# A change to a kernel

A Trainium2 kernel in Tile for eight cores. Each change is traced through the code before it is run; then its result is given, and at the end why.

## The inputs

From the reference program:

~~~python
kernel_name = 'mk_adaln_d1_jaxref_r4_884b7f'
~~~

The reference program's inputs, by name, type and shape, before any split over the cores:

~~~text
L0_attn_x: bfloat16 [2, 1024, 512]
L0_attn_Wq: bfloat16 [512, 2048]
L0_attn_Wk: bfloat16 [512, 512]
L0_attn_Wv: bfloat16 [512, 512]
L0_attn_Wo: bfloat16 [2048, 512]
L0_ffn_w_gate_up: bfloat16 [4096, 512]
L0_ffn_w_proj: bfloat16 [512, 2048]
L0_c: bfloat16 [2, 512]
L0_wmod: bfloat16 [512, 3072]
~~~

## The kernel

This version passes the check below.

~~~python
import ml_dtypes
import numpy as np
import concourse.bass as bass
import concourse.tile as tile
from concourse import mybir
BF = mybir.dt.bfloat16
F32 = mybir.dt.float32
AF = mybir.ActivationFunctionType
ALU = mybir.AluOpType
AX = mybir.AxisListType
EIGHT = ("core_a", "core_b", "hbm")
GROUPS = [list(range(8))]
S = 1024
def input_shard_spec():
    return {
        "L0_attn_x": (None, EIGHT, None),
        "L0_attn_Wq": (None, EIGHT),
        "L0_attn_Wk": (None, EIGHT),
        "L0_attn_Wv": (None, EIGHT),
        "L0_ffn_w_gate_up": (EIGHT, None),
        "L0_ffn_w_proj": (None, EIGHT),
        "L0_wmod": (None, EIGHT),
    }
def _tables():
    half = 32
    inv = 1.0 / 10000.0 ** (np.arange(half, dtype=np.float32) / half)
    ang = np.arange(S, dtype=np.float32)[:, None] * inv[None, :].astype(np.float32)
    cos = np.cos(ang).T
    sin = np.sin(ang).T
    c = np.tile(cos, (4, 1))
    s = np.concatenate([-sin, sin, -sin, sin], axis=0)
    ident = np.eye(128, dtype=np.float32)
    perm = ident[:, np.arange(128) ^ 32]
    cst = np.concatenate([ident, perm], axis=1)
    rope = np.concatenate([c, s], axis=1)
    return cst.astype(ml_dtypes.bfloat16), rope.astype(ml_dtypes.bfloat16)
class Steps:
    def __init__(self):
        self.now = 0
        self.due = []
    def later(self, delay, fn, rank=1):
        self.due.append((self.now + delay, rank, fn))
    def tick(self):
        self.now += 1
        run = [(k, f) for t, k, f in self.due if t <= self.now]
        self.due = [d for d in self.due if d[0] > self.now]
        for _, f in sorted(run, key=lambda d: d[0]):
            f()
    def drain(self):
        while self.due:
            self.tick()
def kernel(tc, ins, outs):
    nc = tc.nc
    x, wq, wk, wv, wo = (ins["L0_attn_" + n] for n in ("x", "Wq", "Wk", "Wv", "Wo"))
    wgu, wpr, cin, wmod = (ins[n] for n in ("L0_ffn_w_gate_up", "L0_ffn_w_proj", "L0_c", "L0_wmod"))
    out = outs[0]
    cst_np, rope_np = _tables()
    cst_d = nc.inline_tensor(cst_np, name="cst_tab")
    rope_d = nc.inline_tensor(rope_np, name="rope_tab")
    V, A, G, T = nc.vector, nc.scalar, nc.gpsimd, nc.tensor
    SYNC = mybir.DependencyInfo(mybir.DependencyClass.Sync, mybir.DependencyReason.DATA)
    st = Steps()
    later = st.later
    with (
        tc.sbuf_pool(name="const", bufs=1) as cp,
        tc.sbuf_pool(name="work", bufs=2) as wp,
        tc.sbuf_pool(name="pw", bufs=4) as pw,
        tc.psum_pool(name="ps_o", bufs=2) as ps_o,
        tc.psum_pool(name="ps_g", bufs=2) as ps_g,
    ):
        s_cm = tc.psum_pool(name="ps_s", bufs=2)
        ps_s = s_cm.__enter__()
        def gbank(dt=F32, shape=(128, 512)):
            return ps_g.tile(list(shape), dt, name="g", tag="g")
        def ctile(shape, dt, name):
            return cp.tile(shape, dt, name=name)
        xs = [ctile([128, 512], BF, f"xs{b}") for b in range(2)]
        cst = ctile([128, 256], BF, "cst")
        c8 = ctile([8, 128], BF, "c8")
        wqkv = ctile([128, 4, 448], BF, "wqkv")
        rope = ctile([128, 2, S], BF, "rope")
        wo_sb = ctile([128, 16, 512], BF, "wo_sb")
        zmine = [ctile([128, 512], BF, f"zm{b}") for b in range(2)]
        zall = [ctile([128, 8, 512], BF, f"za{b}") for b in range(2)]
        mmine = ctile([128, 12], BF, "mmine")
        mall = ctile([128, 8, 12], BF, "mall")
        wg_a = ctile([128, 8, 4, 512], BF, "wg_a")
        wp_a = ctile([128, 8, 2, 512], BF, "wp_a")
        ot = [ctile([128, 8, 256], BF, f"ot{b}") for b in range(2)]
        at = [ctile([128, 8, 256], BF, f"at{b}") for b in range(2)]
        ones = ctile([128, 128], BF, "ones")
        okall = ctile([128, 8, 2], BF, "okall")
        tokall = ctile([128, 8, 4], BF, "tokall")
        neghalf = ctile([128, 1], F32, "neghalf")
        qT = [[ctile([128, 2, 512], BF, f"qT{b}{h}") for h in range(2)] for b in range(2)]
        kz = [[ctile([128, 512], BF, f"kz{b}{h}") for h in range(2)] for b in range(2)]
        v1 = [[ctile([128, 4, 65], BF, f"v1{b}{h}") for h in range(2)] for b in range(2)]
        mod = ctile([128, 24, 2], F32, "mod")
        gbc = ctile([128, 2, 2, 512], BF, "gbc")
        wb = [ctile([128, 4, 448], BF, f"wb{b}") for b in range(2)]
        ident, perm = cst[:, 0:128], cst[:, 128:256]
        early_cm = tc.sbuf_pool(name="early", bufs=1)
        ep = early_cm.__enter__()
        wm = ep.tile([128, 4, 384], BF, name="wm")
        wg_in = ep.tile([128, 4, 512], BF, name="wg_in")
        wp_in = ctile([128, 4, 256], BF, "wp_in")
        wg_m = ep.tile([128, 4, 512], BF, name="wg_m")
        wp_m = ctile([128, 2, 512], BF, "wp_m")
        shared = [t[:] for t in (*zall, mall, wg_a, wp_a, okall, tokall, *at)]
        with (
            tc.manual_schedule(),
            tc.collective(replica_groups=GROUPS, shared_outs=shared, sems=19) as cc,
        ):
            sem = iter(cc.sems)
            def exchange(dst, src, block=False, **pat):
                s_ = next(sem)
                inc = cc.remote_dma_broadcast_einops(dst, src, remote_sem=s_, **pat)
                return cc.wait_inc(s_, inc, acquire=[dst], block_collective=block)
            nc.sync.dma_start(out=xs[0][:], in_=x[0])
            nc.scalar.dma_start(out=c8[:], in_=cin[:, :].rearrange("b (k p) -> (b k) p", p=128))
            nc.scalar.dma_start(out=cst[:, 0:128], in_=cst_d[:, 0:128])
            nc.sync.dma_start(out=wm[:], in_=wmod[:, :].rearrange("(k p) n -> p k n", p=128))
            nc.scalar.dma_start(out=wg_in[:], in_=wgu[:, :].rearrange("(t p) d -> p t d", p=128))
            nc.sync.dma_start(out=xs[1][:], in_=x[1])
            nc.sync.dma_start(out=wqkv[:, :, 0:256], in_=wq[:, :].rearrange("(k p) n -> p k n", p=128))
            nc.scalar.dma_start(out=wqkv[:, :, 256:320], in_=wk[:, :].rearrange("(k p) n -> p k n", p=128))
            nc.sync.dma_start(out=wqkv[:, :, 320:384], in_=wk[:, :].rearrange("(k p) n -> p k n", p=128))
            nc.scalar.dma_start(out=wqkv[:, :, 384:448], in_=wv[:, :].rearrange("(k p) n -> p k n", p=128))
            zero = ctile([128, 128], BF, "zero")
            V.memset(zero[:], 0.0)
            G.memset(neghalf[:], -0.5)
            G.memset(ones[:], 1.0)
            for b in range(2):
                for h in range(2):
                    G.memset(v1[b][h][:, :, 64:65], 1.0)
            sel = ctile([128, 2], BF, "sel")
            G.memset(sel[:], 0.0)
            G.memset(sel[0:64, 0:1], 1.0)
            G.memset(sel[64:128, 1:2], 1.0)
            def warm(n):
                w_ = ps_o.tile([128, 512], F32, name="warm", tag="o")
                for _ in range(n):
                    T.matmul(w_[:], lhsT=zero[:], rhs=zero[:].unsqueeze(1).broadcast_to([128, 4, 128]), start=True, stop=True)
            def rstd(var_ap, mul, eps, name):
                ve = wp.tile([128, 1], F32, name="ve_" + name, tag="ve")
                V.tensor_scalar(out=ve[:], in0=var_ap, scalar1=mul, scalar2=eps, op0=ALU.mult, op1=ALU.add)
                rs = wp.tile([128, 1], F32, name="rs_" + name, tag="rs")
                G.tensor_tensor(out=rs[:], in0=ve[:], in1=neghalf[:], op=ALU.pow)
                return rs
            def ln_stats(src, name):
                s6 = wp.tile([128, 6], F32, name="st_" + name, tag="st")
                V.bn_stats(out=s6[:], in_=src)
                mv = wp.tile([128, 2], F32, name="mv_" + name, tag="mv")
                V.bn_aggr(out=mv[:], in_=s6[:])
                return mv, rstd(mv[:, 1:2], 1.0, 1e-5, name)
            def ln_apply(src, dst, mv, rs):
                return V.tensor_scalar(out=dst, in0=src, scalar1=mv[:, 0:1], scalar2=rs[:], op0=ALU.subtract, op1=ALU.mult)
            def transpose4(src_chunks):
                pt = gbank(BF, (128, 4, 128))
                for i, s_ in enumerate(src_chunks):
                    T.transpose(pt[:, i, :], s_, ident)
                return pt
            v3 = lambda a: a.rearrange("p (g e) -> p g e", e=64)
            def quant(src, n, name, pool_):
                ng = n // 64
                sc = wp.tile([128, 4 * ng], F32, name="sc" + name, tag="sc")
                scb = ctile([128, 4 * ng], BF, "scb" + name)
                th = ctile([128, 4 * ng], F32, "th" + name)
                dst = pool_.tile([128, 4, n], BF, name="q" + name)
                ab = [pool_.tile([128, n], BF, name="ab" + name, tag="ab" + name, bufs=4) for t in range(4)]
                sg = [pool_.tile([128, n], BF, name="sg" + name, tag="sg" + name, bufs=4) for t in range(4)]
                def red(t0, t1):
                    V.tensor_reduce(out=sc[:, t0 * ng:t1 * ng], in_=src[:, t0:t1, :].rearrange("p t (g e) -> p (t g) e", e=64),
                                    axis=AX.X, op=ALU.add, apply_absolute_value=True)
                def scales(t0=0, t1=4):
                    w = slice(t0 * ng, t1 * ng)
                    V.tensor_scalar(out=scb[:, w], in0=sc[:, w], scalar1=1.0 / 64.0, scalar2=1e-8, op0=ALU.mult, op1=ALU.max)
                    V.tensor_scalar(out=th[:, w], in0=scb[:, w], scalar1=0.501953125, scalar2=None, op0=ALU.mult)
                def act(t):
                    A.activation(ab[t][:], src[:, t, :], AF.Abs)
                    A.activation(sg[t][:], src[:, t, :], AF.Sign)
                def pool(t):
                    bc = lambda a: a[:, t * ng:(t + 1) * ng].unsqueeze(2).broadcast_to([128, ng, 64])
                    G.tensor_tensor(out=v3(sg[t][:]), in0=v3(sg[t][:]), in1=bc(scb[:]), op=ALU.mult)
                    G.tensor_tensor(out=v3(ab[t][:]), in0=v3(ab[t][:]), in1=bc(th[:]), op=ALU.subtract)
                def fin(t):
                    V.scalar_tensor_tensor(out=dst[:, t, :], in0=ab[t][:], scalar=0.0, in1=sg[t][:], op0=ALU.is_gt, op1=ALU.mult)
                return red, scales, act, pool, fin, dst
            g_red, g_scales, g_act, g_pool, g_fin, qg = quant(wg_in, 512, "g", ep)
            def flip(q_, c, dst):
                pt = transpose4([q_[:, t, c * 128:(c + 1) * 128] for t in range(4)])
                later(1, lambda: A.copy(dst[:, c, :], pt[:].rearrange("p a b -> p (a b)")))
            zt = [wp.tile([128, 512], BF, name=f"z{b}", tag="z") for b in range(2)]
            warm(10)
            m0 = ln_stats(xs[0][:], "a0")
            ln_apply(xs[0][:], zt[0][:], *m0)
            cps = ps_o.tile([128, 8], BF, name="cps", tag="o")
            T.transpose(cps[:], c8[:], ident[0:8, 0:8])
            pt = transpose4([zt[0][:, i * 128:(i + 1) * 128] for i in range(4)])
            ct = ctile([128, 8], BF, "ct")
            V.tensor_copy(ct[:], cps[:])
            cth = ctile([128, 8], F32, "cth")
            A.activation(cth[:], ct[:], AF.Tanh, scale=0.5)
            V.tensor_copy(zmine[0][:], pt[:].rearrange("p a b -> p (a b)"))
            exchange(zall[0][:], zmine[0][:], repeat="R p f -> S p R f")
            cs1 = ctile([128, 8], F32, "cs1")
            V.scalar_tensor_tensor(out=cs1[:], in0=cth[:], scalar=1.0, in1=ct[:], op0=ALU.add, op1=ALU.mult)
            csil = ctile([128, 2, 4], BF, "csil")
            V.tensor_scalar(out=csil[:].rearrange("p b k -> p (b k)"), in0=cs1[:], scalar1=0.5, scalar2=None, op0=ALU.mult)
            warm(2)
            mps = ps_o.tile([128, 3, 2], F32, name="mps", tag="o")
            for i in range(3):
                for k in range(4):
                    T.matmul(mps[:, i, :], lhsT=wm[:, k, i * 128:(i + 1) * 128], rhs=csil[:, :, k], start=(k == 0), stop=(k == 3))
            mflat = mps[:].rearrange("p a b -> p (a b)")
            V.tensor_copy(mmine[:, 0:6], mflat)
            m_done = V.tensor_tensor(out=mmine[:, 6:12], in0=mflat, in1=mmine[:, 0:6], op=ALU.subtract)
            exchange(mall[:], mmine[:], repeat="R p f -> S p R f")
            m1 = ln_stats(xs[1][:], "a1")
            warm(13)
            g_red(0, 2)
            ln_apply(xs[1][:], zt[1][:], *m1)
            g_scales(0, 2)
            pt1 = transpose4([zt[1][:, i * 128:(i + 1) * 128] for i in range(4)])
            for t in range(3):
                g_act(t)
            g_pool(0)
            g_pool(1)
            z1_done = A.copy(zmine[1][:], pt1[:].rearrange("p a b -> p (a b)"))
            warm(3)
            def after(dma, inst):
                tc.add_manual_dep(dma.ins, inst.ins.name, SYNC, reason="keep the DMA engines free for the exchange")
            after(nc.sync.dma_start(out=cst[:, 128:256], in_=cst_d[:, 128:256]), m_done)
            after(nc.sync.dma_start(out=rope[:], in_=rope_d[:, :].rearrange("p (t s) -> p t s", t=2)), m_done)
            after(nc.sync.dma_start(out=wp_in[:], in_=wpr[:, :].rearrange("(t p) h -> p t h", p=128)), m_done)
            exchange(zall[1][:], zmine[1][:], repeat="R p f -> S p R f")
            V.tensor_tensor(out=mod[:].rearrange("p (r i) b -> p r (i b)", i=3), in0=mall[:, :, 0:6], in1=mall[:, :, 6:12], op=ALU.add)
            sab = ctile([128, 4, 2], BF, "sab")
            V.tensor_copy(sab[:], mod[:, 0:4, :])
            cap = ctile([128, 4, 2], F32, "cap")
            V.tensor_scalar(out=cap[:], in0=mod[:, 4:8, :], scalar1=1.0, scalar2=None, op0=ALU.add)
            def scale_w(b):
                for k in range(4):
                    if k == 3 and b == 0:
                        A.activation(wb[b][:, k, :], wqkv[:, k, :], AF.Copy, scale=cap[:, k, b:b + 1])
                    else:
                        V.tensor_scalar(out=wb[b][:, k, :], in0=wqkv[:, k, :], scalar1=cap[:, k, b:b + 1], scalar2=None, op0=ALU.mult)
            scale_w(0)
            bps = ps_o.tile([128, 3, 2], F32, name="bps", tag="o")
            for m in range(3):
                for k in range(4):
                    T.matmul(bps[:, m, :], lhsT=wqkv[:, k, m * 128:(m + 1) * 128], rhs=sab[:, k, :], start=(k == 0), stop=(k == 3))
            qb = ctile([128, 3, 2], F32, "qb")
            V.tensor_copy(qb[:], bps[:])
            scale_w(1)
            bvp = ps_o.tile([1, 2, 64], F32, name="bvp", tag="o")
            for b in range(2):
                for k in range(4):
                    T.matmul(bvp[:, b, :], lhsT=sab[:, k, b:b + 1], rhs=wqkv[:, k, 384:448], start=(k == 0), stop=(k == 3))
            bv = ctile([1, 2, 64], BF, "bv")
            V.tensor_copy(bv[:], bvp[:])
            g_red(2, 4)
            g_scales(2, 4)
            cbp = ctile([128, 4, 2], F32, "cbp")
            gate = ctile([128, 2, 4, 2], F32, "gate")
            def gates():
                V.tensor_scalar(out=cbp[:], in0=mod[:, 16:20, :], scalar1=1.0, scalar2=None, op0=ALU.add)
                for gi, base in ((0, 8), (1, 20)):
                    src = mod[:, base:base + 4, :]
                    gs = wp.tile([128, 4, 2], F32, name=f"gs{gi}", tag="gs")
                    V.tensor_scalar(out=gs[:], in0=src, scalar1=0.0, scalar2=2.0, op0=ALU.is_ge, op1=ALU.mult)
                    ng_ = wp.tile([128, 4, 2], F32, name=f"gn{gi}", tag="gn")
                    V.tensor_scalar(out=ng_[:], in0=src, scalar1=-1.0, scalar2=None, op0=ALU.mult)
                    ga_ = wp.tile([128, 4, 2], F32, name=f"gab{gi}", tag="gab")
                    V.tensor_tensor(out=ga_[:], in0=ng_[:], in1=src, op=ALU.max)
                    V.tensor_scalar(out=ga_[:], in0=ga_[:], scalar1=0.25, scalar2=0.5 if gi else 1.0, op0=ALU.max, op1=ALU.mult)
                    V.scalar_tensor_tensor(out=gate[:, gi, :, :], in0=gs[:], scalar=-1.0, in1=ga_[:], op0=ALU.add, op1=ALU.mult)
            def gate_rows(b, gi):
                dg = wp.tile([128, 4, 128], BF, name="dg", tag="dg")
                G.tensor_tensor(out=dg[:], in0=ident.unsqueeze(1).broadcast_to([128, 4, 128]),
                                in1=gate[:, gi, :, b:b + 1].broadcast_to([128, 4, 128]), op=ALU.mult)
                def mm():
                    gp = gbank()
                    T.matmul(gp[:], lhsT=ones[:], rhs=dg[:].rearrange("p a b -> p (a b)"), start=True, stop=True)
                    later(1, lambda: A.copy(gbc[:, b, gi, :], gp[:]))
                later(2, mm)
            nm = [ctile([128, 2, 3], BF, f"nm{b}") for b in range(2)]
            qk_scale = [[ctile([128, 1], F32, f"qks{b}{n}") for n in range(2)] for b in range(2)]
            ok = ctile([128, 2], BF, "ok")
            unit_of = (1, 2, 0)
            def norm_mm(b, m, half, sq):
                nps = gbank(F32, (128, 4, 2))
                for j in range(4):
                    T.matmul(nps[:, j, :], lhsT=sq[:, j * 128:(j + 1) * 128], rhs=sel[:], start=True, stop=True)
                u = unit_of[m]
                later(1, lambda: V.tensor_reduce(out=nm[b][:, half, u:u + 1], in_=nps[:].rearrange("p a b -> p (a b)"), axis=AX.X, op=ALU.max))
            def norm_atoms(b, n):
                F = {}
                def a0():
                    n2 = wp.tile([128, 2], BF, name="n2", tag="n2")
                    V.tensor_reduce(out=n2[:, 0:1], in_=nm[b][:, 0:n, 1:3], axis=AX.XY, op=ALU.max)
                    V.tensor_reduce(out=n2[:, 1:2], in_=nm[b][:, 0:n, 0], axis=AX.X, op=ALU.max)
                    F["n2"] = n2
                def a1():
                    F["tp"] = gbank(BF, (1, 2, 128))
                    for i in range(2):
                        T.transpose(F["tp"][:, i, :], F["n2"][:, i:i + 1], ident)
                def a2():
                    m2 = wp.tile([1, 2], F32, name="m2", tag="m2")
                    V.tensor_reduce(out=m2[:], in_=F["tp"][:], axis=AX.X, op=ALU.max)
                    pr = wp.tile([1, 1], F32, name="npr", tag="npr")
                    V.tensor_tensor(out=pr[:], in0=m2[:, 0:1], in1=m2[:, 1:2], op=ALU.mult)
                    sc = wp.tile([1, 1], BF, name="nsc", tag="nsc")
                    V.tensor_scalar(out=sc[:], in0=pr[:], scalar1=64.0 * 3600.0, scalar2=0.125, op0=ALU.is_le, op1=ALU.mult)
                    F["sc"] = sc
                def a3():
                    F["bp"] = gbank(F32, (128, 1))
                    T.matmul(F["bp"][:], lhsT=ones[0:1, :], rhs=F["sc"][:], start=True, stop=True)
                def a4():
                    V.tensor_copy(qk_scale[b][n - 1][:], F["bp"][:])
                    if n == 2:
                        V.tensor_copy(ok[:, b:b + 1], F["bp"][:])
                return [a0, a1, a2, a3, a4]
            def send_ok():
                exchange(okall[:], ok[:], repeat="R p f -> S p R f")
            def load_flag():
                lo = ctile([128, 1], F32, "lo")
                V.tensor_reduce(out=lo[:], in_=okall[:].rearrange("p r f -> p (r f)"), axis=AX.X, op=ALU.min)
                redo = ctile([128, 1], mybir.dt.int32, "redo")
                V.tensor_scalar(out=redo[:], in0=lo[:], scalar1=0.0, scalar2=None, op0=ALU.is_equal)
                return nc.values_load(redo[0:1, 0:1], min_val=0, max_val=1)
            def exact_attention(b, ps_t):
                sf = zall[0][:].rearrange("p r f -> p (r f)").bitcast(F32)[:, 0:1024]
                pf = zall[1][:].rearrange("p r f -> p (r f)")[:, 0:1024]
                ptf = zall[1][:].rearrange("p r f -> p (r f)")[:, 1024:2048]
                on = wp.tile([128, 4, 64], BF, name="onx", tag="on")
                mx = wp.tile([128, 2], F32, name="mx", tag="rc")
                for qi in range(8):
                    n = (qi + 1) * 128
                    for h in range(4):
                        hf, m = h % 2, h // 2
                        ps = slice(64 * hf, 64 * hf + 64)
                        for c in range(0, n, 512):
                            w = min(512, n - c)
                            s_ = ps_t.tile([128, 512], F32, name="sx", tag="t")
                            T.matmul(s_[:, 0:w], lhsT=qT[b][qi // 4][ps, m, qi % 4 * 128:qi % 4 * 128 + 128],
                                     rhs=kz[b][c // 512][ps, 0:w], start=True, stop=True)
                            A.activation(sf[:, c:c + w], s_[:, 0:w], AF.Copy, scale=0.125)
                        G.affine_select(out=sf[:, n - 128:n], in_=sf[:, n - 128:n], pattern=[[-1, 128]], base=0, channel_multiplier=1,
                                        compare_op=ALU.is_ge, fill=-3.0e38)
                        V.tensor_reduce(out=mx[:, 0:1], in_=sf[:, 0:n], axis=AX.X, op=ALU.max)
                        V.tensor_scalar(out=sf[:, 0:n], in0=sf[:, 0:n], scalar1=mx[:, 0:1], scalar2=-1.0e4, op0=ALU.subtract, op1=ALU.max)
                        A.activation(pf[:, 0:n], sf[:, 0:n], AF.Exp)
                        pt = gbank(BF, (128, 8, 128))
                        for kb in range(qi + 1):
                            T.transpose(pt[:, kb, :], pf[:, kb * 128:(kb + 1) * 128], ident)
                        V.tensor_copy(ptf[:, 0:n], pt[:].rearrange("p a b -> p (a b)")[:, 0:n])
                        o = ps_o.tile([128, 65], F32, name="ox", tag="o")
                        for kb in range(qi + 1):
                            T.matmul(o[:], lhsT=ptf[:, kb * 128:(kb + 1) * 128], rhs=v1[b][kb // 4][:, kb % 4, :], start=(kb == 0), stop=(kb == qi))
                        V.reciprocal(out=mx[:, 1:2], in_=o[:, 64:65])
                        V.tensor_scalar(out=on[:, h, :], in0=o[:, 0:64], scalar1=mx[:, 1:2], scalar2=None, op0=ALU.mult)
                    pt = gbank(BF, (128, 8, 128))
                    for c in range(2):
                        T.transpose(pt[:, c, :], on[:, 2 * c:2 * c + 2, :].rearrange("p a b -> p (a b)"), ident)
                    V.tensor_copy(ot[b][:, qi, :], pt[:, 0:2, :].rearrange("p a b -> p (a b)"))
            def redo_exact(ps_t):
                tok = wp.tile([128, 4], BF, name="tok", tag="n2")
                for i, t in enumerate((zall[0], zall[1], at[0], at[1])):
                    V.memset(t[:], 0.0)
                    V.tensor_copy(tok[:, i:i + 1], t[:, 0, 0:1])
                exchange(tokall[:], tok[:], block=True, repeat="R p f -> S p R f")
                for b in range(2):
                    exact_attention(b, ps_t)
                    exchange(at[b][:], ot[b][:], rearrange="R p S f -> S p R f")
                for b in (1, 0):
                    fst[b].clear()
                    run(wo_atoms(b))
                    st.drain()
                    run(gu_atoms(b, A))
                    st.drain()
                    p_, ss_ = proj_atoms(b, ps_t)
                    run([lambda: (p_[0](), p_[2](), p_[1](), ss_(), p_[3]())])
                    st.drain()
            def qkv_atoms(b, half, on_act):
                za = zall[b]
                r0 = half * 4
                ts = slice(half * 512, half * 512 + 512)
                def qk(m):
                    pp = gbank()
                    for k in range(4):
                        T.matmul(pp[:], lhsT=wb[b][:, k, m * 128:(m + 1) * 128], rhs=za[:, r0:r0 + 4, k * 128:(k + 1) * 128],
                                 start=(k == 0), stop=(k == 3))
                    qs = wp.tile([128, 512], BF, name="qs", tag="qs")
                    t1 = wp.tile([128, 512], BF, name="t1", tag="t1")
                    t2 = wp.tile([128, 512], BF, name="t2", tag="t2")
                    nsq = wp.tile([128, 512], BF, name="nsq", tag="nsq")
                    def evac():
                        if on_act:
                            A.activation(qs[:], pp[:], AF.Identity, bias=qb[:, m, b:b + 1])
                        else:
                            V.tensor_scalar(out=qs[:], in0=pp[:], scalar1=qb[:, m, b:b + 1], scalar2=None, op0=ALU.add)
                        later(1, rot)
                        later(1, lambda: G.tensor_tensor(out=t1[:], in0=qs[:], in1=rope[:, 0, ts], op=ALU.mult))
                        later(2, lambda: G.tensor_tensor(out=nsq[:], in0=qs[:], in1=qs[:], op=ALU.mult))
                        later(3, lambda: norm_mm(b, m, half, nsq), 3)
                    def rot():
                        pr = gbank()
                        T.matmul(pr[:], lhsT=perm, rhs=qs[:], start=True, stop=True)
                        def add():
                            V.tensor_tensor(out=t2[:], in0=pr[:], in1=rope[:, 1, ts], op=ALU.mult)
                            V.tensor_tensor(out=qT[b][half][:, m, :] if m < 2 else kz[b][half][:], in0=t1[:], in1=t2[:], op=ALU.add)
                        later(1, add, 2)
                    later(1, evac)
                def vv():
                    vp = gbank(F32, (128, 4, 64))
                    def mm(js):
                        for j in js:
                            for k in range(4):
                                T.matmul(vp[:, j, :], lhsT=za[:, r0 + j, k * 128:(k + 1) * 128], rhs=wb[b][:, k, 384:448], start=(k == 0), stop=False)
                            T.matmul(vp[:, j, :], lhsT=ones[0:1, :], rhs=bv[:, b, :], start=False, stop=True)
                    def second():
                        mm((2, 3))
                        later(1, lambda: V.tensor_copy(v1[b][half][:, :, 0:64], vp[:]))
                    mm((0, 1))
                    later(1, second, 3)
                nop = lambda: None
                return [lambda: qk(2), nop, lambda: qk(0), nop, lambda: qk(1), nop, vv]
            t22 = [ot[h][:].rearrange("p a b -> p (a b)")[:, 0:512] for h in range(2)]
            def qkv_all(b):
                za = zall[b]
                units = [(m, h) for h in range(2) for m in (2, 0, 1)]
                sq = (qT[1][0], qT[1][1], ot[1][:].rearrange("p a b -> p (a b)")[:, 1024:2048].rearrange("p (a s) -> p a s", a=2))
                t2s = [ot[h][:].rearrange("p a b -> p (a b)")[:, 0:512] for h in range(2)]
                qs_, gate_ = {}, []
                def proj(i):
                    m, half = units[i]
                    pp = (ps_s if i % 2 == 0 else ps_o).tile([128, 512], F32, name="pp", tag="so"[i % 2])
                    for k in range(4):
                        T.matmul(pp[:], lhsT=wb[b][:, k, m * 128:(m + 1) * 128],
                                 rhs=za[:, 4 * half:4 * half + 4, k * 128:(k + 1) * 128], start=(k == 0), stop=(k == 3))
                    qs = qs_[i] = ep.tile([128, 512], BF, name="qs2", tag="qs2", bufs=5)
                    gate_.append(A.activation(qs[:], pp[:], AF.Identity, bias=qb[:, m, b:b + 1]))
                    if m < 2:
                        A.activation(sq[m][:, half, :], pp[:], AF.Square, bias=qb[:, m, b:b + 1])
                    else:
                        G.tensor_tensor(out=sq[m][:, half, :], in0=qs[:], in1=qs[:], op=ALU.mult)
                def rot(i):
                    m, half = units[i]
                    qs = qs_.pop(i)
                    pr = gbank()
                    T.matmul(pr[:], lhsT=perm, rhs=qs[:], start=True, stop=True)
                    t1, t2 = qT[b][half][:, m % 2, :], t2s[half]
                    ts = slice(half * 512, half * 512 + 512)
                    A.copy(t2, pr[:])
                    V.tensor_tensor(out=t1, in0=qs[:], in1=rope[:, 0, ts], op=ALU.mult)
                    V.tensor_tensor(out=t2, in0=t2, in1=rope[:, 1, ts], op=ALU.mult)
                    V.tensor_tensor(out=t1 if m < 2 else kz[b][half][:], in0=t1, in1=t2, op=ALU.add)
                def norms(half):
                    nps = gbank(F32, (128, 3, 4, 2))
                    for u, m in enumerate((2, 0, 1)):
                        for j in range(4):
                            T.matmul(nps[:, u, j, :], lhsT=sq[m][:, half, j * 128:(j + 1) * 128], rhs=sel[:], start=True, stop=True)
                    V.tensor_reduce(out=nm[b][:, half, :], in_=nps[:].rearrange("p u a b -> p u (a b)"), axis=AX.X, op=ALU.max)
                def vv(half):
                    vp = ps_o.tile([128, 4, 64], F32, name="vp", tag="o")
                    for j in range(4):
                        for k in range(4):
                            T.matmul(vp[:, j, :], lhsT=za[:, half * 4 + j, k * 128:(k + 1) * 128], rhs=wb[b][:, k, 384:448], start=(k == 0), stop=False)
                        T.matmul(vp[:, j, :], lhsT=ones[0:1, :], rhs=bv[:, b, :], start=False, stop=True)
                    A.copy(v1[b][half][:, :, 0:64], vp[:])
                na = norm_atoms(b, 1)
                proj(0)
                g_act(3)
                proj(1)
                rot(0)
                proj(2)
                rot(1)
                vv(0)
                rot(2)
                g_pool(2)
                proj(3)
                norms(0)
                proj(4)
                na[0]()
                rot(3)
                proj(5)
                na[1]()
                na[2]()
                rot(4)
                g_pool(3)
                vv(1)
                norms(1)
                na[3]()
                na[4]()
                rot(5)
                g_fin(0)
                g_fin(1)
                return gate_[3]
            fst = [{} for _ in range(2)]
            lateq = {}
            def wo_atoms(b):
                F = fst[b]
                def mm(j0):
                    if j0 == 0:
                        F["wop"] = gbank()
                    for j in range(j0, j0 + 4):
                        T.matmul(F["wop"][:], lhsT=at[b][:, j // 2, (j % 2) * 128:(j % 2) * 128 + 128], rhs=wo_sb[:, j, :],
                                 start=(j == 0), stop=(j == 15))
                    if j0 == 12:
                        later(1, ln2)
                def ln2():
                    x1 = F["x1"] = lateq["lp"].tile([128, 512], F32, name=f"x1{b}")
                    V.tensor_tensor(out=x1[:], in0=F["wop"][:], in1=gbc[:, b, 0, :], op=ALU.mult)
                    V.tensor_tensor(out=x1[:], in0=x1[:], in1=xs[b][:], op=ALU.add)
                    mv, rs = ln_stats(x1[:], f"f{b}")
                    def fin():
                        z2 = wp.tile([128, 512], BF, name="z2", tag="z")
                        ln_apply(x1[:], z2[:], mv, rs)
                        later(2 if b == 0 else 1, lambda: tr(z2))
                    later(2 if b == 0 else 1, fin)
                def tr(z2):
                    pt = transpose4([z2[:, i * 128:(i + 1) * 128] for i in range(4)])
                    h2 = F["h2"] = lateq["lp"].tile([128, 4, 128], BF, name=f"h2{b}")
                    def ev():
                        for k in range(4):
                            V.tensor_scalar(out=h2[:, k, :], in0=pt[:, k, :], scalar1=cbp[:, k, b:b + 1],
                                            scalar2=mod[:, 12 + k, b:b + 1], op0=ALU.mult, op1=ALU.add)
                    later(1, ev)
                return [lambda j=j: mm(j) for j in (0, 4, 8, 12)]
            def gu_atoms(b, sq_eng):
                F = fst[b]
                def half(pg, hc, i0):
                    for i in (i0, i0 + 1):
                        r, o_ = (hc + i) // 4, ((hc + i) % 4) * 128
                        for k in range(4):
                            T.matmul(pg[:, i, :], lhsT=wg_a[:, r, k, o_:o_ + 128], rhs=F["h2"][:, k, :], start=(k == 0), stop=(k == 3))
                def gate_done():
                    pg = F["pg"]
                    th = wp.tile([128, 4, 128], BF, name="th", tag="th")
                    u = F["u"] = wp.tile([128, 4, 128], BF, name="u", tag="u")
                    def a1():
                        A.activation(th[:], pg, AF.Tanh, scale=0.5)
                        later(1, lambda: V.scalar_tensor_tensor(out=u[:], in0=th[:], scalar=1.0, in1=pg, op0=ALU.add, op1=ALU.mult))
                    if lateq.get("wide"):
                        a1()
                    else:
                        later(1, a1)
                def up_done(j):
                    pu, u = F["pu"], F["u"]
                    if j == 0:
                        F["hh"] = lateq["lp"].tile([128, 16, 128], BF, name=f"hh{b}", tag="hh")
                        F["sq"] = lateq["lp"].tile([128, 16, 128], BF, name=f"sq{b}", tag="sq")
                    hh, sq = F["hh"], F["sq"]
                    js = slice(4 * j, 4 * j + 4)
                    def a1():
                        V.tensor_tensor(out=hh[:, js, :], in0=u[:], in1=pu, op=ALU.mult)
                        if sq_eng is A:
                            later(2, lambda: A.activation(sq[:, js, :], hh[:, js, :], AF.Square))
                        else:
                            G.tensor_tensor(out=sq[:, js, :], in0=hh[:, js, :], in1=hh[:, js, :], op=ALU.mult)
                    later(1, a1)
                def atom(j, w):
                    wide = lateq.get("wide")
                    if w % 2 == 0:
                        t_ = wide.tile([128, 4, 128], F32, name="gu", tag="t") if wide else gbank(F32, (128, 4, 128))
                        F["pg" if w == 0 else "pu"] = t_[:]
                    if w < 2:
                        half(F["pg"], 4 * j, 2 * w)
                        if w == 1:
                            gate_done()
                    else:
                        half(F["pu"], 16 + 4 * j, 2 * (w - 2))
                        if w == 3:
                            up_done(j)
                return [lambda j=j, w=w: atom(j, w) for j in range(4) for w in range(4)]
            def zhalf(b, c):
                return zall[b][:].rearrange("p r f -> p (r f)").rearrange("p (c r f) -> p c r f", c=2, r=8)[:, c]
            def proj_atoms(b, ps_t, delay=2):
                F = fst[b]
                def mm(c, j0):
                    cs_ = slice(256 * c, 256 * c + 256)
                    if j0 == 0:
                        F["yp", c] = ps_t.tile([128, 256], F32, name="yp", tag="t")
                    for j in range(j0, j0 + 8):
                        T.matmul(F["yp", c][:], lhsT=F["hh"][:, j, :], rhs=wp_a[:, j // 2, j % 2, cs_], start=(j == 0), stop=(j == 15))
                    if j0 == 8:
                        later(delay, lambda: fin(c))
                def ss(j0=0, j1=16):
                    if j0 == 0:
                        F["sp"] = ps_o.tile([128, 1], F32, name="sp", tag="o")
                    for j in range(j0, j1):
                        T.matmul(F["sp"][:], lhsT=F["sq"][:, j, :], rhs=ones[:, 0:1], start=(j == 0), stop=(j == 15))
                    def r():
                        F["rr"] = rstd(F["sp"][:], 1.0 / 8192.0, float(np.finfo(np.float32).eps), f"r{b}")
                    if j1 == 16:
                        later(1, r)
                def fin(c):
                    cs_ = slice(256 * c, 256 * c + 256)
                    y1 = wp.tile([128, 256], F32, name="y1", tag="y1")
                    V.scalar_tensor_tensor(out=y1[:], in0=F["yp", c][:], scalar=F["rr"][:], in1=gbc[:, b, 1, cs_], op0=ALU.mult, op1=ALU.mult)
                    y = wp.tile([128, 256], BF, name="y", tag="y")
                    V.tensor_tensor(out=y[:], in0=y1[:], in1=F["x1"][:, cs_], op=ALU.add)
                    dst = zhalf(b, c)
                    exchange(dst, y[:], repeat="R p f -> S p R f")
                    nc.sync.dma_start(out=out[b].rearrange("(r p) f -> p r f", p=128)[:, :, cs_], in_=dst)
                return [lambda c=c, j=j: mm(c, j) for c in range(2) for j in (0, 8)], ss
            groups = []
            for b in range(2):
                for qi in range(8):
                    for g0 in range(0, qi + 1, 2):
                        groups.append((b, qi, g0, min(2, qi + 1 - g0)))
            stile, ptile, otile = {}, {}, {}
            def emit_s(i, keep_warm=0):
                b, qi, g0, n = groups[i]
                s_ = stile[i] = ps_s.tile([128, 2, 2, 2, 128], F32, name="s", tag="s")
                for _ in range(keep_warm):
                    T.matmul(s_[:, 0], lhsT=zero[:], rhs=zero[:].unsqueeze(1).broadcast_to([128, 4, 128]), start=True, stop=True)
                for kk in range(n):
                    kb = g0 + kk
                    ks = slice(kb % 4 * 128, kb % 4 * 128 + 128)
                    q_ = slice(qi % 4 * 128, qi % 4 * 128 + 128)
                    for hf in range(2):
                        ps = slice(64 * hf, 64 * hf + 64)
                        T.matmul(s_[:, hf, kk, :, :], lhsT=kz[b][kb // 4][ps, ks], rhs=qT[b][qi // 4][ps, :, q_], start=True, stop=True,
                                 tile_position=(64 * hf, 0))
            def emit_exp(i):
                n = groups[i][3]
                p_ = ptile[i] = pw.tile([128, 2, 2, 2, 128], BF, name="p", tag="p")
                A.activation(p_[:, :, 0:n], stile.pop(i)[:, :, 0:n], AF.Exp, scale=qk_scale[groups[i][0]][groups[i][1] // 4][:])
            def emit_mask(i):
                b, qi, g0, n = groups[i]
                if g0 + n == qi + 1:
                    pd = ptile[i][:, :, n - 1]
                    G.affine_select(out=pd, in_=pd, pattern=[[0, 2], [0, 2], [1, 128]], base=0, channel_multiplier=-1,
                                    compare_op=ALU.is_ge, fill=0.0)
            def emit_pv(i):
                b, qi, g0, n = groups[i]
                if g0 == 0:
                    otile[b, qi] = ps_o.tile([128, 4, 65], F32, name="o", tag="o")
                o, p_ = otile[b, qi], ptile.pop(i)
                for kk in range(n):
                    kb = g0 + kk
                    for h in range(4):
                        T.matmul(o[:, h, :], lhsT=p_[:, h % 2, kk, h // 2, :], rhs=v1[b][kb // 4][:, kb % 4, :],
                                 start=(kb == 0 and h == 0), stop=(kb == qi), skip_group_check=True)
                if g0 + n == qi + 1:
                    if qi == 7:
                        normalize(b, qi)
                    else:
                        later(1, lambda: normalize(b, qi), 0)
            def normalize(b, qi):
                o = otile.pop((b, qi))
                rc = wp.tile([128, 4], F32, name="rc", tag="rc")
                V.reciprocal(out=rc[:], in_=o[:, :, 64])
                on = wp.tile([128, 4, 64], BF, name="on", tag="on")
                V.tensor_tensor(out=on[:], in0=o[:, :, 0:64], in1=rc[:].unsqueeze(2).broadcast_to([128, 4, 64]), op=ALU.mult)
                def tr():
                    op = ps_o.tile([128, 2, 128], BF, name="op", tag="o")
                    for c in range(2):
                        T.transpose(op[:, c, :], on[:, 2 * c:2 * c + 2, :].rearrange("p a b -> p (a b)"), ident)
                    def ev():
                        V.tensor_copy(ot[b][:, qi, :], op[:].rearrange("p a b -> p (a b)"))
                        if qi == 7:
                            exchange(at[b][:], ot[b][:], rearrange="R p S f -> S p R f")
                    if qi == 7:
                        ev()
                    else:
                        later(1, ev, -1)
                later(2 if b == 1 and qi == 7 else 1, tr, 0)
            def spin(n):
                w_ = gbank()
                for _ in range(n):
                    T.matmul(w_[:], lhsT=zero[:], rhs=zero[:].unsqueeze(1).broadcast_to([128, 4, 128]), start=True, stop=True)
            def run(atoms):
                for a in atoms:
                    st.tick()
                    a()
            wo_gate = qkv_all(0)
            p_red, p_scales, p_act, p_pool, p_fin, qp = quant(wp_in, 256, "p", cp)
            def send_g():
                exchange(wg_a[:], wg_m[:], repeat="R p c h -> S p R c h")
            def send_p():
                exchange(wp_a[:], wp_m[:], repeat="R p c h -> S p R c h")
            def p_start():
                p_red(0, 4)
                p_scales()
            def p_two(t):
                p_act(t)
                p_pool(t)
            for h in range(4):
                after(nc.sync.dma_start(out=wo_sb[:, 4 * h:4 * h + 4, :], in_=wo[512 * h:512 * (h + 1), :].rearrange("(j p) n -> p j n", p=128)), wo_gate)
            nb = len(groups) // 2
            seq0 = [[] for _ in range(nb)]
            seq1 = [[] for _ in range(nb)]
            h0 = qkv_atoms(1, 0, True)[::2]
            seq = seq0 + seq1
            nb2 = 2 * nb
            def put(at_, atoms, every=1):
                for k, a in enumerate(atoms):
                    seq[at_ + k // every].append(a)
            h1 = qkv_atoms(1, 1, True)[::2]
            gu0 = gu_atoms(0, G)
            put(2, [lambda t=t: g_fin(t) for t in (2, 3)], 1)
            put(0, norm_atoms(0, 2))
            for c, at_ in enumerate((4, 6, 7, 9)):
                put(at_, [lambda c=c: flip(qg, c, wg_m)])
            put(10, [send_g])
            for u, at_ in zip(h0 + h1[1:3] + h1[0:1] + h1[3:4], (0, 2, 5, 8, 11, 13, 16, 18)):
                put(at_, [u])
            put(14, norm_atoms(1, 1))
            put(8, [gates])
            put(nb + 1, norm_atoms(1, 2), 1)
            put(nb + 5, [send_ok])
            for k, (b, gi) in enumerate(((0, 0), (0, 1), (1, 0), (1, 1))):
                put((9, nb + 4, nb + 5, nb + 6)[k], [lambda b=b, gi=gi: gate_rows(b, gi)])
            put(17, [lambda: p_red(0, 2)])
            put(18, [lambda: p_red(2, 4), p_scales])
            put(nb + 2, [lambda t=t: p_two(t) for t in range(4)])
            put(nb + 5, [lambda t=t: p_fin(t) for t in range(4)])
            put(nb + 9, [lambda c=c: flip(qp, c, wp_m) for c in range(2)], 1)
            put(nb + 12, [send_p])
            def to_late():
                lateq["late"] = late_cm = tc.sbuf_pool(name="late", bufs=1, reuse_waits="tile")
                early_cm.__exit__(None, None, None)
                lateq["lp"] = late_cm.__enter__()
            put(nb + 4, [to_late])
            put(nb + 4, wo_atoms(0))
            put(nb + 13, gu0[:7])
            emit_s(0)
            emit_s(1)
            for i in range(nb2):
                if 1 < i + 1 < nb2:
                    emit_s(i + 1, 1 if i < 3 else 0)
                emit_exp(i)
                st.tick()
                emit_mask(i)
                if i > 1:
                    emit_pv(i - 2)
                for a in seq[i]:
                    a()
            emit_pv(nb2 - 2)
            emit_pv(nb2 - 1)
            s_cm.__exit__(None, None, None)
            t_cm = tc.psum_pool(name="ps_t", bufs=4, reuse_waits="tile")
            ps_t = lateq["wide"] = t_cm.__enter__()
            run(gu0[7:])
            p0, ss0 = proj_atoms(0, ps_t, 4)
            run(wo_atoms(1))
            st.tick()
            p0[0]()
            p0[1]()
            ss0()
            st.tick()
            p0[2]()
            spin(2)
            st.tick()
            p0[3]()
            st.tick()
            run(gu_atoms(1, A))
            p1, ss1 = proj_atoms(1, ps_t)
            st.drain()
            run([lambda: (p1[0](), p1[2](), ss1(), p1[1](), p1[3]())])
            st.drain()
            flag = load_flag()
            with tc.If(flag != 0, preferred_fallthrough_block=False):
                redo_exact(ps_t)
            t_cm.__exit__(None, None, None)
            lateq["late"].__exit__(None, None, None)
~~~

## The check

Each version is built for the chip and then run in the instruction-level simulator with its race detector on. The run must end, and the outputs must be finite and agree with the reference within bounds. A version can fail by a data race, a semaphore race, a deadlock, NaN or inf, wrong values, a read of memory that it has not written, or a refusal by the build. The simulator fills memory that was never written with NaN and refuses most reads of bytes that still belong to an earlier tile. Tile gives a tile its slot at its first write; tiles of one tag take their slots in the order in which the code first writes them, while other ready work may be reordered; a deadlock over slots is found when the kernel is built.

## Change 1, to the kernel above

~~~diff
--- before.py
+++ after.py
@@ -388,9 +388,15 @@
                 ts = slice(half * 512, half * 512 + 512)
                 def qk(m):
                     pp = gbank()
-                    for k in range(4):
-                        T.matmul(pp[:], lhsT=wb[b][:, k, m * 128:(m + 1) * 128], rhs=za[:, r0:r0 + 4, k * 128:(k + 1) * 128],
-                                 start=(k == 0), stop=(k == 3))
+                    def mm(ks):
+                        for k in ks:
+                            T.matmul(pp[:], lhsT=wb[b][:, k, m * 128:(m + 1) * 128], rhs=za[:, r0:r0 + 4, k * 128:(k + 1) * 128],
+                                     start=(k == 0), stop=(k == 3))
+                    def second():
+                        mm((2, 3))
+                        later(1, evac)
+                    mm((0, 1))
+                    later(1, second, 3)
                     qs = wp.tile([128, 512], BF, name="qs", tag="qs")
                     t1 = wp.tile([128, 512], BF, name="t1", tag="t1")
                     t2 = wp.tile([128, 512], BF, name="t2", tag="t2")
@@ -411,7 +417,6 @@
                             V.tensor_tensor(out=t2[:], in0=pr[:], in1=rope[:, 1, ts], op=ALU.mult)
                             V.tensor_tensor(out=qT[b][half][:, m, :] if m < 2 else kz[b][half][:], in0=t1[:], in1=t2[:], op=ALU.add)
                         later(1, add, 2)
-                    later(1, evac)
                 def vv():
                     vp = gbank(F32, (128, 4, 64))
                     def mm(js):
@@ -706,7 +711,7 @@
             for c, at_ in enumerate((4, 6, 7, 9)):
                 put(at_, [lambda c=c: flip(qg, c, wg_m)])
             put(10, [send_g])
-            for u, at_ in zip(h0 + h1[1:3] + h1[0:1] + h1[3:4], (0, 2, 5, 8, 11, 13, 16, 18)):
+            for u, at_ in zip(h0 + h1[1:3] + h1[0:1] + h1[3:4], (0, 2, 5, 8, 10, 12, 15, 18)):
                 put(at_, [u])
             put(14, norm_atoms(1, 1))
             put(8, [gates])
~~~

### Trace

1. The diff, hunk by hunk.
 - Hunk 1, inside `qk(m)`: the four accumulating matmuls into `pp` (tag "g", pool `ps_g`, bufs=2) become `mm((0, 1))` at once and `second` one tick later at rank 3. `second` issues k=2,3 and schedules `evac` one tick after that.
 - Hunk 2: the old `later(1, evac)` goes.
 - Hunk 3: three batch-1 units move from steps 11, 13, 16 to 10, 12, 15.
 - No new tile, shape, semaphore or pool appears.

2. Names and flags. `second` names `evac`, defined later in the same `qk` call. `second` runs only from a later `tick()`, so the name is bound. `start=(k == 0)` is in the first half and `stop=(k == 3)` in the second, each issued once. Could an intervening matmul break the open group? The Trainium skill's PSUM page says `first_mm` clears the has_written bits of the bank that holds its output. `pp` is `(128, 512)` F32, a full 2 KiB bank, so other tiles live in other banks and their starts leave its bits alone.

3. New timing for a unit at step i: first half i, second half i+1, `evac` i+2, `rot` and t1 i+3, nsq i+4, `add` i+4 at rank 2, `norm_mm` i+5 at rank 3, reduce i+6. `add` used to be at i+3 and the reduce at i+5. With `nb` = 1+1+2+2+3+3+4+4 = 20, batch 1 begins at group 20.

4. Do later readers still come after the writers?
 - Half 0 units at 0, 2, 5 have adds at 4, 6, 9 and reduces at 6, 8, 11. `norm_atoms(1, 1)` a0 is at 14, and `emit_s(20)` is in iteration 19.
 - Half 1 units at 10, 12, 15 have adds at 14, 16, 19 and reduces at 16, 18, 21. `put(nb + 1, norm_atoms(1, 2), 1)` puts a0 at 21. `st.tick()` precedes `for a in seq[i]`, so the last reduce is written before a0 reads it. This is an exact fit: 15+6 = 21.
 - `kz[1][1]` is first read for qi ≥ 4, well after 19.

5. The main question: can the longer-lived `pp` jam the two "g" banks? Between its halves a `pp` needs a later TensorE instruction before release. A third bank may wait for a VectorE or ScalarE read written slightly later, provided that read needs no TensorE work behind the waiting matmul. Iteration order is `emit_s(i+1)`, `emit_exp(i)`, tick by rank, mask, `emit_pv(i-2)`, atoms. A ScalarE release at t+1 sits behind `emit_exp(t+1)`, whose `emit_s(t+1)` was already issued in iteration t.

6. Steps 0 to 4, units A (0) and B (2).
 - t0: ppA. t1: A second half, then a1 writes `tp`: two live.
 - t2: `evac` A frees ppA, a2 frees `tp`, then ppB.
 - t3: `rot` A takes the other bank, B second half, then a3 wants a bank with ppB and prA live. B's second half is already ahead of a3 at TensorE, so `evac` B at t4 needs nothing behind a3; `add` A at t4 runs on VectorE and needs only prA and t1. A bank comes free.
 - t4: `evac` B, `add` A, a4, then flip c0.

7. Steps 5 to 9, unit C (5).
 - t5: prB, the copy of the flip, npsA, then ppC with prB and npsA live. Both are freed on VectorE at t6 by `add` B and the reduce, whose TensorE inputs are already issued.
 - t6: both freed, C second half, flip c1. t7: `evac` C, the flip copy, npsB, flip c2.
 - t8: `rot` C is third behind npsB and the flip tile; the reduce and the ScalarE copy of the same tick free them. Then `vv` opens vp.
 - t9: `add` C, vp second half, flip c3: two live.

8. Step 10, the first moved unit. The tick frees vp and the flip, and `norm_mm` C writes npsC; the atom opens ppD. At t11, `gate_rows(0, 0)` from step 9 has its `mm` due at rank 1, ahead of `second` D at rank 3. Live: npsC and ppD, with gp third. ppD cannot be released here, since its second half is behind gp at TensorE. npsC can: its reduce is due in the same tick on VectorE, reads matmuls issued at t10, and has ahead of it only `normalize` for qi=4, whose last PV matmul was issued at t10. So gp takes npsC's bank, then D's second half runs. At t12 gp's copy and `evac` D free both, and ppE opens.

9. Steps 13 to 16, units E (12) and F (15).
 - t13: prD, E second half. t14: `evac` E, `add` D: none live.
 - t15: prE, npsD, then the atoms in append order: ppF, then a1's `tp`. Four tiles are in play, and ppF cannot go until its second half, which is behind `tp`. So both prE and npsD must be released.
 - At t16 the reduce of npsD and `add` E are both on VectorE. The reduce needs issued matmuls; `add` E needs prE and t1, a GpSimd product issued in tick 15 from `qs` evacuated at t14. VectorE's a2, which does need `tp`, is an atom of step 16 and follows both. No `normalize` falls at t16 (they are at 3, 4, 6, 8, 11, 14, 18). ppF and `tp` therefore get the two banks in turn; no cycle.

10. Steps 16 to 21. t16: F second half, a2 frees `tp`. t17: `evac` F, npsE, a3's bp. t18: `rot` F waits for the npsE reduce in that tick; vp then waits for a4's VectorE copy of bp, which is ready. t19: `add` F, vp second half. t20: vp copied, npsF. t21: reduce. From here the order matches the old schedule: F's `rot` is at 18 and its reduce at 21, as before.

11. The `work` tags, bufs=2. `qs` is first written at 2, 4, 7, 12, 14, 17 and last read two ticks later, at 4, 6, 9, 14, 16, 19. The third write at 7 follows the first tile's last read at 4, and 17 follows 14. t1, t2 and nsq live a single tick. None is squeezed.

12. Ordering and engines. All accesses go through tiles, so Tile places the semaphores, including `evac` after both halves. The skill states that matmuls start and complete in program order, so the split halves add up in order. Operands and engines are unchanged, and `redo_exact` does not use `qkv_atoms`. `flip` and `send_g` keep their order: the last flip copy is in tick 10, before the `send_g` atom.

13. Weighing. No fault was found. The riskiest spots are gp at t11 and `tp` at t15, where an unfinished `pp` holds one of two banks. They close through `later(1, lambda: V.tensor_reduce(out=nm[b][:, half, u:u + 1], ...` and `later(1, add, 2)`, neither of which needs TensorE work queued behind the waiter. What remains is how strictly the builder treats a release written after the waiting tile. The forecast is a pass.

Verdict before the run: it passes the check (chance of passing: 84 in 100).

### Result

The version passed the check.

## Why change 1 passed

A near version read memory that it had not written, or went out of bounds:

~~~text
concourse.bass_interp.WorkerFailure: Worker process crashed during simulation: 1 (exit code 1), 2 (exit code 1), 3 (exit code 1), 4 (exit code 1), 5 (exit code 1), 6 (exit code 1), 7 (exit code 1), 8 (exit code 1)
Worker 1 raised RuntimeError: Attempt to read data for sbuf tensor nm1_354 (id: 85) accessed memory that's partially uninitialized
(The other workers' errors are in this exception's `raised`, and on stderr.)
~~~

From that version to this one:

~~~diff
--- before.py
+++ after.py
@@ -712,5 +712,5 @@
                 put(at_, [lambda c=c: flip(qg, c, wg_m)])
             put(10, [send_g])
-            for u, at_ in zip(h0 + h1[1:3] + h1[0:1] + h1[3:4], (0, 2, 5, 8, 11, 13, 16, 18)):
+            for u, at_ in zip(h0 + h1[1:3] + h1[0:1] + h1[3:4], (0, 2, 5, 8, 10, 12, 15, 18)):
                 put(at_, [u])
             put(14, norm_atoms(1, 1))
~~~

The easiest break was in program order, not the banks. After the split, a `qk` unit placed at step i runs `second` at i+1, `evac` at i+2, `norm_mm` at i+5 and its `V.tensor_reduce(out=nm[b][:, half, u:u + 1], ...` at i+6, one step later than before.

The last unit of half 1 is `h1[0:1]`, `qk(2)`, whose `unit_of` column is 0. `put(nb + 1, norm_atoms(1, 2), 1)` with `nb` = 20 puts `a0` at step 21, and `a0` reads `nm[b][:, 0:n, 0]`. With the unit at 15 the write falls in tick 21, and `st.tick()` runs before `for a in seq[i]`, so it comes first by exactly nothing to spare.

The near version kept that unit at 16. Its write came at 22, after the read at 21; Tile by itself adds no dependency of a read on a write the code has not yet issued. The message names `nm1_354` as partly uninitialized, and the likely reader is `a0`'s second reduce, because columns 1 and 2 (units at 11 and 13) were complete at 17 and 19. The kernel before the change also had 16, protected by the shorter chain: 16+5 = 21.

The rule comes from the code's order and the message. The split accumulation itself holds: each `pp` fills a whole 2 KiB bank, and `first_mm` clears only its own bank, by the Trainium skill's PSUM page.

On a chip. No chip run of this version is shown, and a pass in the simulator leaves that open.

The trace in hindsight. The forecast was right. Step 4 decided it: "15+6 = 21", with the tick ahead of the atoms; the near version's 16+6 = 22 confirms that count. Steps 5 to 10 left one doubt, stated in step 13: whether the builder accepts a bank release written after the waiting tile. The build accepted it for the two banks of tag "g", so the result settles that for this order. Step 13 named the bank waits at t11 and t15 as the riskiest spots, although the tightest margin was the one in step 4.

To carry over. When a unit in a tick-scheduled kernel is split so that its chain grows by one step, recount its last write against the fixed step of each reader, including whether the tick runs before that step's atoms.
